# A change to a kernel

A Trainium2 kernel in raw Bass. Each change is traced through the code before it is run; then its result is given, and at the end why.

## The kernel

This version passes the check below. Parts that the changes do not touch are left out, as marked.

~~~python
from contextlib import ExitStack
import concourse.bass as bass
from concourse import mybir
F32 = mybir.dt.float32
F32R = mybir.dt.float32r
BF16 = mybir.dt.bfloat16
I32 = mybir.dt.int32
U32 = mybir.dt.uint32
I8 = mybir.dt.int8
ALU = mybir.AluOpType
ACT = mybir.ActivationFunctionType
AX = mybir.AxisListType
P = 128
NUM_HEADS = 16
# ... lines 15 to 18 left out
def wait(eng, sem, value):
    if isinstance(value, int) and value <= 0:
        return
    eng.wait_ge(sem, value)
class Chain:
    def __init__(self, eng, sem, base):
        self.eng, self.sem, self.base, self.n = eng, sem, base, 0
    def did(self, ins):
        ins.then_inc(self.sem, 1)
        self.n += 1
    def settle(self):
        self.eng.wait_ge(self.sem, self.base + self.n)
# ... lines 31 to 35 left out
def is_last(i, count):
    return isinstance(i, int) and i == count - 1
def is_first(i):
    return isinstance(i, int) and i == 0
def telephone_moe(nc, x, g, wqkv, wo, wg, we, out):
    B, S, D = x.shape
    T = B * S
    E = wg.shape[1]
    CAP = P
    KT = D // P
    H, DH = NUM_HEADS, D // NUM_HEADS
    SCALE = float(DH) ** -0.5
    NT = T // P
    TB = 4
    NB = NT // TB
# ... lines 51 to 55 left out
    assert D == 512 and E == 128 and DH == 32 and CAP == 128
    x_rows = x.rearrange("b s d -> (b s) d")
    out_rows = out.rearrange("b s d -> (b s) d")
    xa_rows = nc.dram_tensor("xa_rows", [T, D], F32, kind="Internal")
    xpx_rows = nc.dram_tensor("xpx_rows", [T, D], F32, kind="Internal")
    yb_rows = nc.dram_tensor("yb_rows", [E * CAP, D], F32, kind="Internal")
    ctx = ExitStack()
    early = ExitStack()
    with ctx:
        def sb(name, shape, dt=F32, where=ctx):
            return where.enter_context(nc.sbuf_tensor(name, shape, dt))
        def sem(name):
            return ctx.enter_context(nc.semaphore(name))
        def sems(name, n):
            return [sem(f"{name}{k}") for k in range(n)]
        wqkv_hi = sb("wqkv_hi", [P, KT, 3 * D], F32R)
        wqkv_lo = sb("wqkv_lo", [P, KT, 3 * D], F32R)
        wo_hi = sb("wo_hi", [P, KT, D], F32R)
# ... lines 74 to 80 stand in the diff
        slot2 = sb("slot2", [P, NT], I32)
        w1 = sb("w1", [P, NT])
        w2 = sb("w2", [P, NT])
        def early_sb(name, shape, dt=F32):
            return sb(name, shape, dt, early)
        tri = early_sb("tri", [P, P], BF16)
# ... lines 87 to 89 left out
        tile_no = early_sb("tile_no", [P, NT])
        lane = early_sb("lane", [P, 1])
        gvec = early_sb("gvec", [P, KT])
        wgate = early_sb("wgate", [P, KT, E])
        raw = early_sb("raw", [P, 2, KT * D])
        x1 = early_sb("x1", [P, TB, D])
        xa1 = early_sb("xa1", [P, TB, D])
        xp1 = early_sb("xp1", [P, TB, D])
        xT1 = early_sb("xT1", [P, 2, KT, P])
# ... lines 99 to 123 left out
        before = early_sb("before", [P, TB, 2 * E], BF16)
# ... lines 125 to 131 left out
        zsum = early_sb("zsum", [P, NT])
        nmax = early_sb("nmax", [P, NT])
        ga = early_sb("ga", [P, NT])
        gb = early_sb("gb", [P, NT])
        gc = early_sb("gc", [P, NT])
        wexp = early_sb("wexp", [P, EB, KT, D])
        idx_now = early_sb("idx_now", [P, EB], I32)
        rows = early_sb("rows", [P, EB, D])
        rowsT, ysb = xT1, x1
        early.close()
        q_stack = sb("q_stack", [P, 2, H, 2 * P], F32R)
        k_stack = sb("k_stack", [P, 2, H, 2 * P], F32R)
        kq_hi = sb("kq_hi", [P, 2, GRP, 2 * P], F32R)
        kq_lo = sb("kq_lo", [P, 2, GRP, 2 * P], F32R)
# ... lines 146 to 157 stand in the diff
        mx = sb("mx", [P, 2, 4])
        nmx = sb("nmx", [P, 2, 4])
        psum_row = sb("psum_row", [P, 2, 4])
        rsum = sb("rsum", [P, 2, 4])
        slot_now = sb("slot_now", [P, 2, 2], I32)
        banks = [ctx.enter_context(nc.psum_tensor(f"bank{k}", [P, 512], F32)) for k in range(8)]
        t_ps, logit_ps, pos_ps, table_ps, y_ps = banks[0:2], banks[2:4], banks[4:6], banks[6], banks[2:4]
        score_ps = [[banks[0], banks[1]], [banks[2], banks[3]]]
        pT_ps, o_ps, unit_ps = banks[4], banks[5], banks[6:8]
        const_made = sem("const_made")
        gvec_in, wgate_in, raw_in = sem("gvec_in"), sem("wgate_in"), sems("raw_in", 2)
        weights_split, raw_scaled, raw_rounded = sem("weights_split"), sem("raw_scaled"), sem("raw_rounded")
        x_in = sems("x_in", TB)
        stat_step, route_step, late_step = sem("stat_step"), sem("route_step"), sem("late_step")
        root_wanted, root_made = sem("root_wanted"), sem("root_made")
        xa_made, xn_scaled, xpx_made = sem("xa_made"), sem("xn_scaled"), sem("xpx_made")
        xa_out, xpx_out = sems("xa_out", TB), sems("xpx_out", TB)
        t_done, xT_made = sem("t_done"), sem("xT_made")
        logits_done, logits_kept, logits_ranked = sem("logits_done"), sem("logits_kept"), sem("logits_ranked")
        mask_made, pos_done, pos_read = sem("mask_made"), sem("pos_done"), sem("pos_read")
        place_made, table_done = sem("place_made"), sem("table_done")
        count_done, place2_made, table2_done = sem("count_done"), sem("place2_made"), sem("table2_done")
        ids_made, idsT_done, idx_made = sem("ids_made"), sem("idsT_done"), sem("idx_made")
        nmax_made, z_made, gate_exp = sem("nmax_made"), sem("z_made"), sem("gate_exp")
        wexp_in, rows_in, ysb_out = sems("wexp_in", EB), sems("rows_in", EB), sems("ysb_out", EB)
        idx_copied, rowsT_done, rowsT_made = sem("idx_copied"), sem("rowsT_done"), sem("rowsT_made")
        y_done, y_copied, routing_made = sem("y_done"), sem("y_copied"), sem("routing_made")
        xa3_in, acc_in, acc_out = sems("xa3_in", 2), sems("acc_in", 4), sems("acc_out", 4)
        y1_in, y2_in, slot_copied = sems("y1_in", 2), sems("y2_in", 2), sem("slot_copied")
        init3 = sem("init3")
        xT_tr, xT_hi_made, xT_split = sem("xT_tr"), sem("xT_hi_made"), sem("xT_split")
        kq_done, kq_hi_made, kq_split = sem("kq_done"), sem("kq_hi_made"), sem("kq_split")
        k_stacked, q_stacked = sem("k_stacked"), sem("q_stacked")
# ... lines 191 to 203 stand in the diff
            eng.wait_ge(routing_made, 1)
            for b in range(EB):
                eng.wait_ge(ysb_out[b], 16 * NE)
        @block.sync
        def _(sp):
            def load_x(n, j):
                sp.dma_start(x1[:, j, :], x_rows[bass.ds(n * P, P), :]).then_inc(x_in[j], 16)
            for j in range(TB):
                load_x(j, j)
            sp.dma_start(wgate[:, :, :], wg.rearrange("(p k) e -> p k e", k=KT)).then_inc(wgate_in, 16)
            sp.dma_start(gvec[:, :], g.rearrange("(p k) -> p k", k=KT)).then_inc(gvec_in, 16)
            def load_expert(e, b):
                sp.dma_start(wexp[:, b, :, :], we[bass.ds(e, 1), :, :].rearrange("e (p k) f -> p (e k) f", k=KT)).then_inc(wexp_in[b], 16)
            for b in range(EB):
                load_expert(b, b)
            def norm_body(i):
                for j in range(TB):
                    n = i * TB + j
                    wait(sp, xa_made, n + 1)
                    sp.dma_start(xa_rows[bass.ds(n * P, P), :], xa1[:, j, :]).then_inc(xa_out[j], 16)
                    wait(sp, xpx_made, n + 1)
                    sp.dma_start(xpx_rows[bass.ds(n * P, P), :], xp1[:, j, :]).then_inc(xpx_out[j], 16)
# ... lines 226 to 228 left out
            def expert_loads(i):
                for b in range(EB):
                    n = i * EB + b
                    wait(sp, y_done, n + 1)
# ... lines 233 to 236 left out
            def load_xa3(pair, h):
                sp.dma_start(xa3[:, h, :, :], xa_rows[bass.ds(pair * 2 * P, 2 * P), :].rearrange("(a p) d -> p a d", p=P)).then_inc(xa3_in[h], 16)
            def load_acc(n, slot):
                sp.dma_start(acc[:, slot, :], xpx_rows[bass.ds(n * P, P), :]).then_inc(acc_in[slot], 16)
            def stack(dst, src, done, h):
                for r in range(4):
                    for q in range(4):
                        sp.dma_start(dst[32 * r:32 * r + 32, h, q::4, :].bitcast(F32),
# ... lines 245 to 247 left out
            def stack_pair(pair, h):
                wait(sp, kq_split, pair * 8 + 4)
                wait(sp, score_done, (pair - 1) * 8 + 4)
                stack(k_stack, K_PARTS, k_stacked, h)
                wait(sp, kq_split, pair * 8 + 8)
                stack(q_stack, Q_PARTS, q_stacked, h)
            def store(n, slot):
                wait(sp, fin_done, n * 2 + 2)
                sp.dma_start(out_rows[bass.ds(n * P, P), :], acc[:, slot, :]).then_inc(acc_out[slot], 16)
            load_xa3(0, 0)
            load_xa3(1, 1)
            load_acc(0, 0)
            sp.wait_ge(init3, 2)
            stack_pair(0, 0)
            def pair_body(i, h):
# ... lines 263 to 269 stand in the diff
                        continue
                    k = i if slot > 2 * h else i + 1
                    wait(sp, acc_out[slot], k * 16)
                    load_acc(n, slot)
                if not (last and h == 1):
                    stack_pair(pair + 1, 1 - h)
                if not (is_first(i) and h == 0):
# ... lines 277 to 281 left out
            repeated(sp, NB, body)
            store(NT - 1, 3)
            for k in range(4):
                sp.wait_ge(acc_out[k], 16 * NB)
        @block.gpsimd
        def _(pool):
            gp = nc.gpsimd
            gp.memset(ident[:, :], 0.0).then_inc(const_made, 1)
# ... lines 290 to 296 stand in the diff
            gp.iota(lane[:, :], [[1, 1]], base=0, channel_multiplier=1, allow_small_or_imprecise_dtypes=True).then_inc(const_made, 1)
            gp.memset(prev_cap[:, :], -MASKED).then_inc(const_made, 1)
            gp.memset(above[:, :, :], 1).then_inc(const_made, 1)
            gp.memset(before[:, 0, :], 0.0).then_inc(const_made, 1)
            pool.wait_ge(const_made, CONSTS)
            gp.affine_select(out=ident[:, :], in_=ident[:, :], compare_op=ALU.not_equal, fill=1.0, base=0,
# ... lines 303 to 310 stand in the diff
                             pattern=[[0, 4], [1, P]], channel_multiplier=-1).then_inc(const_made, 1)
            for b in range(B):
                gp.memset(prev_cap[:, b * PER_SEQ:b * PER_SEQ + 1], MASKED).then_inc(const_made, 1)
            def load_raw(c):
                if c < KT:
                    pool.dma_start(raw[:, c % 2, 0:3 * D], wqkv.rearrange("(p k) n -> p k n", k=KT)[:, c, :]).then_inc(raw_in[c % 2], 16)
                else:
                    pool.dma_start(raw[:, c % 2, :].rearrange("p (k n) -> p k n", k=KT), wo.rearrange("(k p) n -> p k n", p=P)).then_inc(raw_in[c % 2], 16)
            def split_raw(c):
                pool.wait_ge(raw_in[c % 2], 16 * (c // 2 + 1))
                if c < KT:
                    part, hi, lo = raw[:, c % 2, 0:3 * D], wqkv_hi[:, c, :], wqkv_lo[:, c, :]
                    gp.tensor_scalar(part, part, gvec[:, c:c + 1], None, ALU.mult).then_inc(raw_scaled, 1)
                    pool.wait_ge(raw_scaled, c + 1)
                else:
                    part, hi, lo = raw[:, c % 2, :], wo_hi[:, :, :].rearrange("p k n -> p (k n)"), wo_lo[:, :, :].rearrange("p k n -> p (k n)")
                gp.tensor_copy(hi, part).then_inc(raw_rounded, 1)
                pool.wait_ge(raw_rounded, c + 1)
                gp.tensor_tensor(lo, part, hi.bitcast(F32), ALU.subtract).then_inc(weights_split, 1)
# ... lines 330 to 333 left out
            def norm_body(i):
                for j in range(TB):
# ... lines 336 to 338 left out
                    gp.tensor_tensor(xp1[:, j, :], xa1[:, j, :], ir2[:, bass.ds(n, 1)].to_broadcast([P, D]), ALU.mult).then_inc(xn_scaled, 1)
                    wait(pool, xn_scaled, n + 1)
                    gp.tensor_tensor(xp1[:, j, :], xp1[:, j, :], x1[:, j, :], ALU.add).then_inc(xpx_made, 1)
# ... lines 342 to 346 left out
            for j in range(TB):
                pool.wait_ge(xa_out[j], 16 * NB)
            pool.wait_ge(idx_made, 1)
            def expert_body(i):
                for b in range(EB):
# ... lines 352 to 354 left out
                    gp.tensor_copy(idx_now[:, b:b + 1], idx_all[:, bass.ds(n, 1)]).then_inc(idx_copied, 1)
                    wait(pool, idx_copied, n + 1)
                    apart(gp.indirect_dma_start(rows[:, b, :], None, xa_rows[:, :],
                                          bass.IndirectOffsetOnAxis(ap=idx_now[:, b:b + 1], axis=0))).then_inc(rows_in[b], 16)
            repeated(pool, NE, expert_body)
            experts_done(pool)
            gp.memset(v_sb[:, 3, :], 0.0).then_inc(init3, 1)
            gp.memset(k_stack[:, 1, :, :].bitcast(F32), 0.0).then_inc(init3, 1)
            def scale_probs(step, s):
# ... lines 364 to 374 stand in the diff
                    wait(pool, slot_copied, n * 2 + 2)
                    apart(gp.indirect_dma_start(y1[:, a, :], None, yb_rows[:, :],
                                          bass.IndirectOffsetOnAxis(ap=slot_now[:, a, 0:1], axis=0))).then_inc(y1_in[a], 16)
                    apart(gp.indirect_dma_start(y2[:, a, :], None, yb_rows[:, :],
# ... lines 379 to 385 stand in the diff
            [("v", 0, 0), ("v", 0, 1)],
            [("wo", 0, 0), ("wo", 0, 1)],
# ... lines 388 to 396 stand in the diff
                return not (is_last(i, NB) and h == 1)
# ... lines 398 to 404 stand in the diff
            n = pair * 2 - 1 if a == 1 else pair * 2
            return n * 2 + c
        CONSUMED = {"xT": xT_split, "kq": kq_split, "v": v_made, "wo": fin_done}
# ... lines 408 to 414 stand in the diff
                n = i * TB + j
                wait(pe, xa_made, n + 1)
                wait(pe, xT_made, n - 1)
                for k in range(KT):
                    ins = nc.tensor.transpose(t_ps[j % 2][:, k * P:(k + 1) * P], strided(xa1[:, j, :], k), ident[:, :])
                ins.then_inc(t_done, 1)
            def logits(i, j):
# ... lines 422 to 424 left out
                for k in range(KT):
                    ins = mm(logit_ps[j % 2][:, 0:E], xT1[:, j % 2, k, :], wgate[:, k, :], start=(k == 0), stop=(k == KT - 1))
                ins.then_inc(logits_done, 1)
            def positions(i, j):
# ... lines 429 to 431 left out
                mm(pos_ps[j % 2][:, 0:2 * E], tri[:, :], mask[:, j, :], start=True, stop=False)
                mm(pos_ps[j % 2][:, 0:2 * E], ones[:, :], before[:, j, :], start=False, stop=True).then_inc(pos_done, 1)
# ... lines 434 to 452 left out
            mm(pos_ps[0][:, 0:2 * E], ones[:, :], before[:, 0, :], start=True, stop=True).then_inc(count_done, 1)
# ... lines 454 to 458 left out
            nc.tensor.transpose(pos_ps[1][:, 0:P], ids[:, :], ident[:, :]).then_inc(idsT_done, 1)
            def rows_transposed(n, b, i):
                wait(pe, rows_in[b], i * 16 + 16)
                wait(pe, rowsT_made, n - 1)
                for k in range(KT):
                    ins = nc.tensor.transpose(t_ps[b % 2][:, k * P:(k + 1) * P], strided(rows[:, b, :], k), ident[:, :])
                ins.then_inc(rowsT_done, 1)
            def expert_product(n, b, i):
# ... lines 467 to 469 left out
                for k in range(KT):
                    ins = mm(y_ps[b % 2][:, :], rowsT[:, b % 2, k, :], wexp[:, b, k, :], start=(k == 0), stop=(k == KT - 1))
                ins.then_inc(y_done, 1)
            rows_transposed(0, 0, 0)
            def expert_body(i):
                for b in range(EB):
                    n = i * EB + b
                    if not (is_last(i, NE) and b == EB - 1):
# ... lines 478 to 481 left out
            pe.wait_ge(weights_split, KT + 1)
            def half(u):
                return unit_ps[u % 2][:, 0:256]
            def split_product(dst, left_hi, left_lo, right_hi, right_lo, done):
                for k in range(KT):
                    for p, (a, b) in enumerate(((left_hi, right_hi), (left_hi, right_lo), (left_lo, right_hi))):
                        ins = mm(dst, a(k), b(k), start=(k == 0 and p == 0), stop=(k == KT - 1 and p == 2))
                ins.then_inc(done, 1)
            def run_unit(unit, u, pair, h):
                kind, a, c = unit
                n = pair * 2 - 1 if a == 1 else pair * 2
                dst = half(u)
# ... lines 494 to 505 stand in the diff
                elif kind == "v":
                    col = 2 * D + c * 256
                    split_product(dst, lambda k: xT_hi[:, k, a * P:(a + 1) * P], lambda k: xT_lo[:, k, a * P:(a + 1) * P],
                                  lambda k: wqkv_hi[:, k, col:col + 256], lambda k: wqkv_lo[:, k, col:col + 256], v_done)
                else:
                    wait(pe, oT_split, n + 1)
                    col = c * 256
                    split_product(dst, lambda k: oT_hi[:, k, :], lambda k: oT_lo[:, k, :],
# ... lines 514 to 517 left out
            def scores(i, h, s):
# ... lines 519 to 521 left out
                step, a, grp = pair * 8 + s, s // 4, s % 4
# ... lines 523 to 525 left out
                wait(pe, probs_made, step - 1)
                dst_prev, dst_cur = score_ps[s % 2]
                for hh in range(4):
                    head = grp * 4 + hh
                    q_part = q_stack[:, h, head, a * P:(a + 1) * P]
                    k_prev = k_stack[:, h, head, 0:P] if a == 1 else k_stack[:, 1 - h, head, P:2 * P]
                    mm(dst_cur[:, hh * P:(hh + 1) * P], q_part, k_stack[:, h, head, a * P:(a + 1) * P], start=True, stop=True)
                    ins = mm(dst_prev[:, hh * P:(hh + 1) * P], q_part, k_prev, start=True, stop=True)
                ins.then_inc(score_done, 1)
            def values(i, h, s):
                if s == -1:
                    if is_first(i) and h == 0:
                        return
                    i, h, s = (i, 0, 7) if h == 1 else (i - 1, 1, 7)
                step, a, grp = (i * 2 + h) * 8 + s, s // 4, s % 4
                n = (i * 2 + h) * 2 + a
# ... lines 542 to 559 stand in the diff
            held = [None, None]
            def run_units(units, pair, h, i):
                for u, unit in units:
                    if not unit_exists(unit, i, h):
                        continue
                    if held[u % 2] is not None:
                        wait(pe, *held[u % 2])
                    run_unit(unit, u, pair, h)
                    held[u % 2] = (CONSUMED[unit[0]], unit_index(unit, pair) + 1)
            body_of[0] = -1
            run_units(list(enumerate(PROJECTION)), -1, 1, -1)
            pe.wait_ge(init3, 2)
            scores(0, 0, 0)
            scores(0, 0, 1)
# ... lines 574 to 589 stand in the diff
            for unit in (("wo", 1, 0), ("wo", 1, 1)):
                u = unit[2]
                wait(pe, *held[u % 2])
                run_unit(unit, u, NP, 0)
                held[u % 2] = (CONSUMED[unit[0]], unit_index(unit, NP) + 1)
        @block.scalar
        def _(act):
            sc = nc.scalar
            def roots(i):
                for r in range(2):
                    wait(act, root_wanted, i * 2 + r + 1)
                    sc.activation(root[:, :], ve[:, :], ACT.Sqrt).then_inc(root_made, 1)
            def front(i):
                for j in range(TB):
# ... lines 604 to 606 left out
                    sc.activation(xT1[:, j % 2, :, :], t_ps[j % 2][:, :], ACT.Copy).then_inc(xT_made, 1)
# ... lines 608 to 610 left out
            def keep(i, j):
# ... lines 612 to 615 left out
                sc.activation(logit_now[:, j, :], logit_ps[j % 2][:, 0:E], ACT.Copy).then_inc(logits_kept, 1)
# ... lines 617 to 624 left out
            act.wait_ge(logits_kept, NT)
            def sums(i):
                for j in range(TB):
# ... lines 628 to 632 left out
                    sc.activation(junk_z[:, j % 2, :], logit_all[:, bass.ds(n, 1), :], ACT.Exp, bias=nmax[:, bass.ds(n, 1)],
                                  scale=ir2[:, bass.ds(n, 1)], accum_out=zsum[:, bass.ds(n, 1)]).then_inc(z_made, 1)
            repeated(act, NB, sums)
            sc.activation(gb[:, :], ga[:, :], ACT.Exp).then_inc(gate_exp, 1)
            def expert_body(i):
                for b in range(EB):
# ... lines 639 to 641 left out
                    sc.activation(ysb[:, b, :], y_ps[b % 2][:, :], ACT.Copy).then_inc(y_copied, 1)
                    wait(act, y_copied, n + 1)
                    act.dma_start(yb_rows[bass.ds(n * P, P), :], ysb[:, b, :]).then_inc(ysb_out[b], 16)
            repeated(act, NE, expert_body)
            experts_done(act)
            def half(u):
                return unit_ps[u % 2][:, 0:256]
            def read_unit(unit, u, pair):
                kind, a, c = unit
# ... lines 651 to 657 stand in the diff
                        wait(act, (k_stacked, q_stacked)[a], (pair + 1) * 256)
                    sc.activation(kq_hi[:, a, c, :], half(u), ACT.Copy).then_inc(kq_hi_made, 1)
# ... lines 660 to 666 stand in the diff
                sc.activation(oT_hi[:, :, :], o_ps[:, :], ACT.Copy).then_inc(oT_hi_made, 1)
            h_now = [0]
            def v_slot(pair, a):
                return 2 * (1 - h_now[0]) + a
            def exps(i, h, s):
                if s >= 8:
                    i, h, s = (i, 1, s - 8) if h == 0 else (i + 1, 0, s - 8)
                step = (i * 2 + h) * 8 + s
                wait(act, nmx_made, step + 1)
                wait(act, pT_done, step - 1)
                for hh in range(4):
                    ins = sc.activation(probs[:, s % 2, hh * P:(hh + 1) * P], score_ps[s % 2][1][:, hh * P:(hh + 1) * P], ACT.Exp,
                                        bias=nmx[:, s % 2, hh:hh + 1], scale=SCALE,
                                        accum_out=psum_row[:, s % 2, hh:hh + 1])
                ins.then_inc(probs_made, 1)
            h_now[0] = 1
            for u, unit in enumerate(PROJECTION):
                read_unit(unit, u, -1)
            exps(0, 0, 0)
            exps(0, 0, 1)
            def body(i):
                for h in range(2):
# ... lines 689 to 701 stand in the diff
            repeated(act, NB, body)
            read_o(NT - 1)
        @block.vector
        def _(dve):
            ve_ = nc.vector
            STATS, ROUTE = 20, 24
            def newton(chain, y, v):
                chain.settle()
                chain.did(ve_.scalar_tensor_tensor(tmp4[:, :], y[:, :], -0.5, y[:, :], ALU.mult, ALU.mult))
                chain.settle()
                chain.did(ve_.tensor_tensor(tmp4[:, :], tmp4[:, :], v[:, :], ALU.mult))
                chain.settle()
                chain.did(ve_.scalar_tensor_tensor(y[:, :], tmp4[:, :], 1.5, y[:, :], ALU.add, ALU.mult))
            def stats(i):
# ... lines 716 to 740 left out
                for j in range(TB):
# ... lines 742 to 745 left out
                    ve_.tensor_scalar(xa1[:, j, :], x1[:, j, :], mv[:, j, 0:1], comb[:, j:j + 1], ALU.subtract, ALU.mult).then_inc(xa_made, 1)
# ... lines 747 to 750 left out
            def route(i):
# ... lines 752 to 779 left out
                for j in range(TB):
                    n = i * TB + j
                    wait(dve, pos_done, n + 1)
                    chain.did(ve_.scalar_tensor_tensor(junk[:, j, :], pos_ps[j % 2][:, 0:E], 1.0, mask[:, j, 0:E], ALU.mult, ALU.mult,
                                                       accum_out=loc4[:, 0, j:j + 1]))
                    chain.settle()
                    ve_.scalar_tensor_tensor(junk[:, j, :], pos_ps[j % 2][:, E:2 * E], 1.0, mask[:, j, E:2 * E], ALU.mult, ALU.mult,
                                             accum_out=loc4[:, 1, j:j + 1]).then_inc(pos_read, 1)
                wait(dve, pos_read, (i + 1) * TB)
                for j in range(TB):
                    n = i * TB + j
                    ve_.tensor_scalar(place[:, j, 0:CAP], iota_row[:, :], loc4[:, 0, j:j + 1], lane[:, :], ALU.is_equal, ALU.mult)
                    ve_.tensor_scalar(place[:, j, CAP:2 * CAP], iota_row[:, :], loc4[:, 0, j:j + 1], tile_no[:, bass.ds(n, 1)],
                                      ALU.is_equal, ALU.mult).then_inc(place_made, 1)
                chain.did(ve_.tensor_copy(loc1[:, now], loc4[:, 0, :]))
                chain.did(ve_.tensor_copy(rank2[:, now], loc4[:, 1, :]))
# ... lines 796 to 802 stand in the diff
                    stats(i + 1)
                route(i)
            repeated(dve, NB, norm_body)
            dve.wait_ge(count_done, 1)
            late = Chain(dve, late_step, 0)
            late.did(ve_.tensor_copy(count1[:, :], pos_ps[0][:, 0:E]))
            late.did(ve_.tensor_tensor(gc[:, :], l2[:, :], l1[:, :], ALU.subtract))
            ve_.scalar_tensor_tensor(nmax[:, :], l1[:, :], -1.0, ir2[:, :], ALU.mult, ALU.mult).then_inc(nmax_made, 1)
            late.settle()
            ve_.tensor_tensor(ga[:, :], gc[:, :], ir2[:, :], ALU.mult).then_inc(nmax_made, 1)
            BASE = late.n
            def second_places(i):
                chain = Chain(dve, late_step, i * 3 * TB + BASE)
                for j in range(TB):
                    n = i * TB + j
                    chain.did(ve_.scalar_tensor_tensor(junk[:, j, :], iota_row[:, :], e2[:, bass.ds(n, 1)], count1[:, :],
                                                       ALU.is_equal, ALU.mult, accum_out=base2[:, bass.ds(n, 1)]))
# ... lines 820 to 824 left out
                for j in range(TB):
                    n = i * TB + j
                    if is_first(i):
                        wait(dve, table_done, NT)
# ... lines 829 to 831 left out
                    ve_.tensor_scalar(place[:, j, CAP:2 * CAP], iota_row[:, :], loc2[:, bass.ds(n, 1)], tile_no[:, bass.ds(n, 1)],
                                      ALU.is_equal, ALU.mult).then_inc(place2_made, 1)
                chain.settle()
            repeated(dve, NB, second_places)
            dve.wait_ge(table2_done, NT)
# ... lines 837 to 842 left out
            def expert_body(i):
                for b in range(EB):
# ... lines 845 to 847 left out
                    ve_.tensor_copy(rowsT[:, b % 2, :, :], t_ps[b % 2][:, :].rearrange("p (k c) -> p k c", k=KT)).then_inc(rowsT_made, 1)
            repeated(dve, NE, expert_body)
            dve.wait_ge(z_made, NT)
            dve.wait_ge(gate_exp, 1)
            def step(ins):
# ... lines 853 to 855 left out
            step(ve_.tensor_tensor(gb[:, :], gb[:, :], ga[:, :], ALU.mult))
            step(ve_.tensor_tensor(gc[:, :], ga[:, :], gb[:, :], ALU.add))
            step(ve_.tensor_scalar(gc[:, :], gc[:, :], GATE_EPS, None, ALU.max))
            step(ve_.reciprocal(zsum[:, :], gc[:, :]))
            step(ve_.tensor_tensor(zsum[:, :], zsum[:, :], ir2[:, :], ALU.mult))
            for gate, e, loc, weight, slot in ((ga, e1, loc1, w1, slot1), (gb, e2, loc2, w2, slot2)):
                step(ve_.tensor_tensor(gate[:, :], gate[:, :], zsum[:, :], ALU.mult))
                step(ve_.tensor_scalar(gc[:, :], loc[:, :], float(CAP), None, ALU.is_lt))
                step(ve_.tensor_tensor(weight[:, :], gate[:, :], gc[:, :], ALU.mult))
                step(ve_.tensor_scalar(gc[:, :], loc[:, :], float(CAP - 1), None, ALU.min))
                step(ve_.scalar_tensor_tensor(gate[:, :], e[:, :], float(CAP), gc[:, :], ALU.mult, ALU.add))
                step(ve_.tensor_copy(slot[:, :], gate[:, :]))
            ve_.memset(tmp4[:, :], 0.0).then_inc(routing_made, 1)
            experts_done(dve)
            def half(u):
                return unit_ps[u % 2][:, 0:256]
            def read_unit(unit, u, pair):
                kind, a, c = unit
# ... lines 874 to 882 stand in the diff
                elif kind == "wo":
                    wait(dve, h_done, idx + 1)
                    slot = (2 * h_now[0] + (0 if a == 0 else -1)) % 4
                    cols = slice(c * 256, (c + 1) * 256)
                    ve_.tensor_tensor(acc[:, slot, cols], half(u), acc[:, slot, cols], ALU.add).then_inc(fin_done, 1)
            h_now = [0]
            MERGE = 2 * 16 + 4
            def merge(i, h, s, chain):
                if s >= 8:
                    i, h, s = (i, 1, s - 8) if h == 0 else (i + 1, 0, s - 8)
                step, a = (i * 2 + h) * 8 + s, s // 4
                prev, cur = score_ps[s % 2]
                wait(dve, score_done, step + 1)
                if h == 0 and a == 0:
                    chain.did(ve_.tensor_scalar(prev[:, :], prev[:, :], prev_cap[:, bass.ds(i, 1)], None, ALU.min))
                    chain.settle()
                chain.did(apart(ve_.copy_predicated(cur[:, :], above[:, :, :], prev[:, :])))
                chain.settle()
                wait(dve, probs_made, step - 1)
# ... lines 902 to 913 stand in the diff
                step = (i * 2 + h) * 8 + s
                wait(dve, probs_made, step + 1)
                wait(dve, probs_scaled, step - 1)
                ve_.reciprocal(rsum[:, s % 2, :], psum_row[:, s % 2, :]).then_inc(rsum_made, 1)
            def split_o(n):
                wait(dve, oT_hi_made, n + 1)
                ve_.tensor_tensor(oT_lo[:, :, :], o_ps[:, :].rearrange("p (k c) -> p k c", k=KT), oT_hi[:, :, :].bitcast(F32),
                                  ALU.subtract).then_inc(oT_split, 1)
            def combine(n, a, slot, i):
                k = i
                wait(dve, acc_in[slot], k * 16 + 16)
                rounds = k * 2 + (slot // 2) + 1
                wait(dve, y1_in[a], rounds * 16)
                wait(dve, y2_in[a], rounds * 16)
                ve_.scalar_tensor_tensor(acc[:, slot, :], y1[:, a, :], w1[:, bass.ds(n, 1)], acc[:, slot, :], ALU.mult, ALU.add).then_inc(comb_step, 1)
                wait(dve, comb_step, n * 2 + 1)
                ve_.scalar_tensor_tensor(acc[:, slot, :], y2[:, a, :], w2[:, bass.ds(n, 1)], acc[:, slot, :], ALU.mult, ALU.add).then_inc(comb_step, 1)
            for u, unit in enumerate(PROJECTION):
                read_unit(unit, u, -1)
# ... lines 933 to 935 left out
            invert_sums(0, 0, 0)
            FIRST = chain.n
            def body(i):
                chain = Chain(dve, merge_step, i * MERGE + FIRST)
                for h in range(2):
# ... lines 941 to 960 stand in the diff
                                read_unit(unit, u, pair)
                            u += 1
                if not is_last(i, NB):
                    assert chain.n == MERGE, chain.n
# ... lines 965 to 971 stand in the diff
_INS = ["L0_attn_x", "L0_attn_g", "L0_attn_Wqkv", "L0_attn_Wo", "L0_ffn_wg", "L0_ffn_we"]
def kernel(**inputs):
    import numpy as np
    from concourse import bacc
    from concourse.bass_utils import run_bass_kernel_spmd
    nc = bacc.Bacc("TRN2", target_bir_lowering=False, num_devices=1)
    arrays, args = {}, []
    for name in _INS:
        a = np.ascontiguousarray(inputs[name])
        arrays[f"in_{name}"] = a
        args.append(nc.dram_tensor(f"in_{name}", a.shape, mybir.dt.from_np(a.dtype), kind="ExternalInput").ap())
    out = nc.dram_tensor("out", arrays["in_L0_attn_x"].shape, F32, kind="ExternalOutput").ap()
# ... lines 984 to 986 left out
~~~

## The check

Each version is built for the chip and then run in the instruction-level simulator with its race detector on. The run must end, and the outputs must be finite and agree with the reference within bounds. A version can fail by a data race, a semaphore race, a deadlock, NaN or inf, wrong values, a read of memory that it has not written, or a refusal by the build. The simulator fills memory that was never written with NaN and refuses most reads of bytes that still belong to an earlier tile.

## Change 1, to the kernel above

~~~diff
--- before.py
+++ after.py
@@ -74,7 +74,6 @@
         wo_lo = sb("wo_lo", [P, KT, D], F32R)
         ident = sb("ident", [P, P])
         above = sb("above", [P, 4, P], I8)
-        keep_cur = sb("keep_cur", [P, 4 * P], BF16)
         keep_prev = sb("keep_prev", [P, 4 * P], BF16)
         prev_cap = sb("prev_cap", [P, NB])
         slot1 = sb("slot1", [P, NT], I32)
@@ -146,12 +145,13 @@
         xT_hi = sb("xT_hi", [P, KT, 2 * P], F32R)
         xT_lo = sb("xT_lo", [P, KT, 2 * P], F32R)
         v_sb = sb("v_sb", [P, 4, D])
+        v_change = sb("v_change", [P, 2, D])
         xa3 = sb("xa3", [P, 2, 2, D])
         acc = sb("acc", [P, 4, D])
         y1 = sb("y1", [P, 2, D])
         y2 = sb("y2", [P, 2, D])
         probs = sb("probs", [P, 2, 4 * P])
-        pT_cur = sb("pT_cur", [P, 2, 4 * P])
+        pT_all = sb("pT_all", [P, 2, 4 * P])
         pT_prev = sb("pT_prev", [P, 2, 4 * P])
         oT_hi = sb("oT_hi", [P, KT, P], F32R)
         oT_lo = sb("oT_lo", [P, KT, P], F32R)
@@ -191,13 +191,14 @@
         v_done, v_made = sem("v_done"), sem("v_made")
         score_done, merge_step, nmx_made = sem("score_done"), sem("merge_step"), sem("nmx_made")
         probs_made, pT_done, pT_made = sem("probs_made"), sem("pT_done"), sem("pT_made")
+        pT_copied, v_changed = sem("pT_copied"), sem("v_changed")
         rsum_made, probs_scaled, pv_done = sem("rsum_made"), sem("probs_scaled"), sem("pv_done")
         oT_hi_made, oT_split = sem("oT_hi_made"), sem("oT_split")
         h_done, comb_step, fin_done = sem("h_done"), sem("comb_step"), sem("fin_done")
         block = ctx.enter_context(nc.Block())
         def strided(ap, k):
             return ap.rearrange("p (c k) -> p k c", k=KT)[:, k, :]
-        CONSTS = 12
+        CONSTS = 11
         def apart(ins):
             return ins.wait_op(const_made, CONSTS, "sem-ge")
         def experts_done(eng):
@@ -263,7 +264,7 @@
                 pair = i * 2 + h
                 last = is_last(i, NB)
                 if not (last and h == 0 or last and h == 1):
-                    wait(sp, xT_tr, pair * 4 + 4)
+                    wait(sp, xT_tr, pair * 2 + 2)
                     load_xa3(pair + 2, h)
                 for n, slot in ((pair * 2 + 1, (2 * h + 1) % 4), (pair * 2 + 2, (2 * h + 2) % 4)):
                     if last and h == 1 and slot == 0:
@@ -290,7 +291,6 @@
             gp.memset(tri[:, :], 1.0).then_inc(const_made, 1)
             gp.memset(ones[:, :], 1.0).then_inc(const_made, 1)
             gp.memset(zeros[:, :], 0.0).then_inc(const_made, 1)
-            gp.memset(keep_cur[:, :], 1.0).then_inc(const_made, 1)
             gp.memset(keep_prev[:, :], 1.0).then_inc(const_made, 1)
             gp.iota(iota_row[:, :], [[1, P]], base=0, channel_multiplier=0, allow_small_or_imprecise_dtypes=True).then_inc(const_made, 1)
             gp.iota(tile_no[:, :], [[1, NT]], base=0, channel_multiplier=0, allow_small_or_imprecise_dtypes=True).then_inc(const_made, 1)
@@ -303,8 +303,6 @@
                              pattern=[[-1, P]], channel_multiplier=1).then_inc(const_made, 1)
             gp.affine_select(out=tri[:, :], in_=tri[:, :], compare_op=ALU.is_gt, fill=0.0, base=0,
                              pattern=[[1, P]], channel_multiplier=-1).then_inc(const_made, 1)
-            gp.affine_select(out=keep_cur[:, :], in_=keep_cur[:, :], compare_op=ALU.is_ge, fill=0.0, base=0,
-                             pattern=[[0, 4], [1, P]], channel_multiplier=-1).then_inc(const_made, 1)
             gp.affine_select(out=keep_prev[:, :], in_=keep_prev[:, :], compare_op=ALU.is_gt, fill=0.0, base=0,
                              pattern=[[0, 4], [-1, P]], channel_multiplier=1).then_inc(const_made, 1)
             gp.affine_select(out=above[:, :, :], in_=above[:, :, :], compare_op=ALU.is_gt, fill=0.0, base=0,
@@ -364,11 +362,22 @@
                 wait(pool, rsum_made, step + 1)
                 part = probs[:, s % 2, :].rearrange("p (h c) -> p h c", h=4)
                 gp.tensor_tensor(part, part, rsum[:, s % 2, :].unsqueeze(2).to_broadcast([P, 4, P]), ALU.mult).then_inc(probs_scaled, 1)
+            def mask_probs(step, s):
+                wait(pool, pT_copied, step + 1)
+                gp.tensor_tensor(pT_prev[:, s % 2, :], pT_all[:, s % 2, :], keep_prev[:, :], ALU.mult).then_inc(pT_made, 1)
+            def change_values(n, j):
+                wait(pool, v_made, n * 2 + 2)
+                wait(pool, pv_done, n * 4 - 4)
+                gp.tensor_tensor(v_change[:, j % 2, :], v_sb[:, (j - 1) % 4, :], v_sb[:, j, :], ALU.subtract).then_inc(v_changed, 1)
+            scale_probs(0, 0)
             def gather_body(i):
                 for j in range(TB):
                     n, a = i * TB + j, j % 2
+                    change_values(n, j)
                     for grp in range(4):
-                        scale_probs(n * 4 + grp, grp)
+                        if not (is_last(i, NB) and j == TB - 1 and grp == 3):
+                            scale_probs(n * 4 + grp + 1, grp + 1)
+                        mask_probs(n * 4 + grp, grp)
                     wait(pool, comb_step, (n - 1) * 2)
                     gp.tensor_copy(slot_now[:, a, 0:1], slot1[:, bass.ds(n, 1)]).then_inc(slot_copied, 1)
                     gp.tensor_copy(slot_now[:, a, 1:2], slot2[:, bass.ds(n, 1)]).then_inc(slot_copied, 1)
@@ -379,7 +388,7 @@
                                           bass.IndirectOffsetOnAxis(ap=slot_now[:, a, 1:2], axis=0))).then_inc(y2_in[a], 16)
             repeated(pool, NB, gather_body)
         SCHEDULE = [
-            [("xT", 0, 0), ("xT", 0, 1), ("xT", 1, 0), ("xT", 1, 1), ("kq", 0, 0)],
+            [("xT", 0, 0), ("xT", 1, 0), ("kq", 0, 0)],
             [("kq", 0, 1), ("kq", 0, 2), ("kq", 0, 3)],
             [("kq", 1, 0), ("kq", 1, 1), ("kq", 1, 2)],
             [("kq", 1, 3), ("wo", 1, 0), ("wo", 1, 1)],
@@ -388,9 +397,10 @@
             [("v", 1, 0)],
             [("v", 1, 1)],
         ]
+        AHEAD = 2
         UNITS = [u for step in SCHEDULE for u in step]
         PROJECTION = [u for u in UNITS if u[0] in ("xT", "kq", "v")]
-        assert len(UNITS) == 20
+        assert len(UNITS) == 18
         def unit_exists(unit, i, h):
             kind, a, _ = unit
             if kind in ("xT", "kq", "v"):
@@ -398,7 +408,9 @@
             return not (a == 1 and is_first(i) and h == 0)
         def unit_index(unit, pair):
             kind, a, c = unit
-            if kind == "xT" or kind == "v":
+            if kind == "xT":
+                return pair * 2 + 2 + a
+            if kind == "v":
                 return pair * 4 + 4 + 2 * a + c
             if kind == "kq":
                 return pair * 8 + 8 + 4 * a + c
@@ -408,7 +420,7 @@
         @block.tensor
         def _(pe):
             mm = nc.tensor.matmul
-            pe.wait_ge(const_made, CONSTS + 5)
+            pe.wait_ge(const_made, CONSTS + 4)
             pe.wait_ge(wgate_in, 16)
             mm(table_ps[:, 0:2 * CAP], zeros[:, 0:P], zeros[:, :], start=True, stop=True)
             def transposes(i, j):
@@ -494,12 +506,12 @@
                 if kind == "xT":
                     if (a, c) == (0, 0):
                         wait(pe, xa3_in[1 - h], unit_rounds(pair, h))
-                    for k in range(2):
-                        ins = nc.tensor.transpose(dst[:, k * P:(k + 1) * P], strided(xa3[:, 1 - h, a, :], 2 * c + k), ident[:, :])
+                    for k in range(KT):
+                        ins = nc.tensor.transpose(unit_ps[u % 2][:, k * P:(k + 1) * P], strided(xa3[:, 1 - h, a, :], k), ident[:, :])
                     ins.then_inc(xT_tr, 1)
                 elif kind == "kq":
                     if (a, c) == (0, 0):
-                        wait(pe, xT_split, pair * 4 + 8)
+                        wait(pe, xT_split, pair * 2 + 4)
                     col = (D if a == 0 else 0) + c * P
                     split_product(dst, lambda k: wqkv_hi[:, k, col:col + P], lambda k: wqkv_lo[:, k, col:col + P],
                                   lambda k: xT_hi[:, k, :], lambda k: xT_lo[:, k, :], kq_done)
@@ -542,18 +554,18 @@
                 slot = 2 * h + a
                 wait(pe, pT_made, step + 1)
                 if grp == 0:
-                    wait(pe, v_made, n * 2 + 2)
+                    wait(pe, v_changed, n + 1)
                     wait(pe, oT_split, n)
-                for probs_T, v_slot, first in ((pT_cur, slot, True), (pT_prev, (slot - 1) % 4, False)):
+                for probs_T, v_part, first in ((pT_all, v_sb[:, slot, :], True), (pT_prev, v_change[:, a, :], False)):
                     for hh in range(4):
                         head = grp * 4 + hh
-                        ins = mm(o_ps[32 * hh:32 * hh + 32, grp * P:(grp + 1) * P], v_sb[:, v_slot, head * DH:(head + 1) * DH],
+                        ins = mm(o_ps[32 * hh:32 * hh + 32, grp * P:(grp + 1) * P], v_part[:, head * DH:(head + 1) * DH],
                                  probs_T[:, s % 2, hh * P:(hh + 1) * P], start=first, stop=not first, tile_position=(0, 32 * hh))
                 ins.then_inc(pv_done, 1)
             def probs_transposed(i, h, s):
                 step = (i * 2 + h) * 8 + s
                 wait(pe, probs_scaled, step + 1)
-                wait(pe, pT_made, step)
+                wait(pe, pT_copied, step)
                 for hh in range(4):
                     ins = nc.tensor.transpose(pT_ps[:, hh * P:(hh + 1) * P], probs[:, s % 2, hh * P:(hh + 1) * P], ident[:, :])
                 ins.then_inc(pT_done, 1)
@@ -574,16 +586,19 @@
             def body(i):
                 body_of[0] = i
                 if not is_first(i):
-                    for u in (18, 19):
+                    for u in (16, 17):
                         held[u % 2] = (CONSUMED[UNITS[u][0]], unit_index(UNITS[u], i * 2 - 1) + 1)
                 for h in range(2):
                     pair, u = i * 2 + h, 0
                     for s in range(8):
+                        ahead = AHEAD if s == 0 else 0
+                        units = list(enumerate(SCHEDULE[s], u))
+                        run_units(units[:ahead], pair, h, i)
                         if not (is_last(i, NB) and h == 1 and s >= 6):
                             scores(i, h, s + 2)
                         values(i, h, s - 1)
                         probs_transposed(i, h, s)
-                        run_units(list(enumerate(SCHEDULE[s], u)), pair, h, i)
+                        run_units(units[ahead:], pair, h, i)
                         u += len(SCHEDULE[s])
             repeated(pe, NB, body)
             values(NB - 1, 1, 7)
@@ -651,7 +666,7 @@
                 idx = unit_index(unit, pair)
                 if kind == "xT":
                     wait(act, xT_tr, idx + 1)
-                    sc.activation(xT_hi[:, 2 * c:2 * c + 2, a * P:(a + 1) * P], half(u), ACT.Copy).then_inc(xT_hi_made, 1)
+                    sc.activation(xT_hi[:, :, a * P:(a + 1) * P], unit_ps[u % 2][:, :], ACT.Copy).then_inc(xT_hi_made, 1)
                 elif kind == "kq":
                     wait(act, kq_done, idx + 1)
                     if c == 0:
@@ -660,7 +675,13 @@
                 elif kind == "v":
                     wait(act, v_done, idx + 1)
                     slot = v_slot(pair, a)
+                    wait(act, v_changed, pair * 2 + 2 + a - 2)
                     sc.activation(v_sb[:, slot, c * 256:(c + 1) * 256], half(u), ACT.Copy).then_inc(v_made, 1)
+            def copy_pT(i, h, s):
+                step = (i * 2 + h) * 8 + s
+                wait(act, pT_done, step + 1)
+                wait(act, pv_done, step - 1)
+                sc.activation(pT_all[:, s % 2, :], pT_ps[:, :], ACT.Copy).then_inc(pT_copied, 1)
             def read_o(n):
                 wait(act, pv_done, n * 4 + 4)
                 wait(act, h_done, n * 2)
@@ -689,13 +710,19 @@
                     h_now[0] = h
                     pair, u = i * 2 + h, 0
                     for s in range(8):
+                        ahead = AHEAD if s == 0 else 0
+                        for unit in SCHEDULE[s][:ahead]:
+                            if unit_exists(unit, i, h):
+                                read_unit(unit, u, pair)
+                            u += 1
                         if s == 0 and not (is_first(i) and h == 0):
                             read_o(pair * 2 - 1)
                         if s == 4:
                             read_o(pair * 2)
+                        copy_pT(i, h, s)
                         if not (is_last(i, NB) and h == 1 and s >= 6):
                             exps(i, h, s + 2)
-                        for unit in SCHEDULE[s]:
+                        for unit in SCHEDULE[s][ahead:]:
                             if unit_exists(unit, i, h):
                                 read_unit(unit, u, pair)
                             u += 1
@@ -796,7 +823,7 @@
                 wait(dve, place_made, (i + 1) * TB)
                 chain.settle()
                 assert chain.n == ROUTE, chain.n
-            dve.wait_ge(const_made, CONSTS + 5 + B)
+            dve.wait_ge(const_made, CONSTS + 4 + B)
             stats(0)
             def norm_body(i):
                 if not is_last(i, NB):
@@ -874,9 +901,9 @@
                 idx = unit_index(unit, pair)
                 if kind == "xT":
                     wait(dve, xT_hi_made, idx + 1)
-                    part = slice(2 * c, 2 * c + 2), slice(a * P, (a + 1) * P)
-                    ve_.tensor_tensor(xT_lo[:, part[0], part[1]], half(u).rearrange("p (k c) -> p k c", k=2),
-                                      xT_hi[:, part[0], part[1]].bitcast(F32), ALU.subtract).then_inc(xT_split, 1)
+                    cols = slice(a * P, (a + 1) * P)
+                    ve_.tensor_tensor(xT_lo[:, :, cols], unit_ps[u % 2][:, :].rearrange("p (k c) -> p k c", k=KT),
+                                      xT_hi[:, :, cols].bitcast(F32), ALU.subtract).then_inc(xT_split, 1)
                 elif kind == "kq":
                     wait(dve, kq_hi_made, idx + 1)
                     ve_.tensor_tensor(kq_lo[:, a, c, :], half(u), kq_hi[:, a, c, :].bitcast(F32), ALU.subtract).then_inc(kq_split, 1)
@@ -902,12 +929,6 @@
                 chain.did(ve_.tensor_reduce(mx[:, s % 2, :], cur[:, :].rearrange("p (h c) -> p h c", h=4), AX.X, ALU.max))
                 chain.settle()
                 ve_.tensor_scalar(nmx[:, s % 2, :], mx[:, s % 2, :], -SCALE, None, ALU.mult).then_inc(nmx_made, 1)
-            def keep_keys(i, h, s):
-                step = (i * 2 + h) * 8 + s
-                wait(dve, pT_done, step + 1)
-                wait(dve, pv_done, step - 1)
-                ve_.tensor_tensor(pT_cur[:, s % 2, :], pT_ps[:, :], keep_cur[:, :], ALU.mult)
-                ve_.tensor_tensor(pT_prev[:, s % 2, :], pT_ps[:, :], keep_prev[:, :], ALU.mult).then_inc(pT_made, 1)
             def invert_sums(i, h, s):
                 if s == 8:
                     i, h, s = (i, 1, 0) if h == 0 else (i + 1, 0, 0)
@@ -941,20 +962,24 @@
                     h_now[0] = h
                     pair, u = i * 2 + h, 0
                     for s in range(8):
+                        ahead = AHEAD if s == 0 else 0
+                        for unit in SCHEDULE[s][:ahead]:
+                            if unit_exists(unit, i, h):
+                                read_unit(unit, u, pair)
+                            u += 1
                         if not (is_last(i, NB) and h == 1 and s == 7):
                             invert_sums(i, h, s + 1)
                         if not (is_last(i, NB) and h == 1 and s >= 6):
                             merge(i, h, s + 2, chain)
-                        keep_keys(i, h, s)
                         if s == 0 and not (is_first(i) and h == 0):
                             split_o(pair * 2 - 1)
                         if s == 4:
                             split_o(pair * 2)
-                        if s == 2 and not (is_first(i) and h == 0):
-                            combine(pair * 2 - 1, 1, (2 * h - 1) % 4, i if h else i - 1)
                         if s == 4:
                             combine(pair * 2, 0, 2 * h, i)
-                        for unit in SCHEDULE[s]:
+                        if s == 6:
+                            combine(pair * 2 + 1, 1, 2 * h + 1, i)
+                        for unit in SCHEDULE[s][ahead:]:
                             if unit_exists(unit, i, h):
                                 if unit[0] == "wo":
                                     wait(dve, comb_step, (pair * 2 - (1 if unit[1] else 0)) * 2 + 2)
@@ -965,7 +990,6 @@
             repeated(dve, NB, body)
             h_now[0] = 0
             split_o(NT - 1)
-            combine(NT - 1, 1, 3, NB - 1)
             for unit in (("wo", 1, 0), ("wo", 1, 1)):
                 wait(dve, comb_step, NT * 2)
                 read_unit(unit, unit[2], NP)
~~~

### Trace

1. Hunks in order:
- `keep_cur` (1024 bytes per partition) goes. `v_change` [P,2,D] (4096 bytes) arrives. `pT_cur` becomes `pT_all`.
- Semaphores `pT_copied` and `v_changed` are new. CONSTS goes 12 to 11.
- SP: the `xT_tr` wait becomes `pair * 2 + 2`.
- Pool: `keep_cur` memset and select go. `mask_probs`, `change_values` and an early `scale_probs(0, 0)` arrive; the loop scales one step ahead.
- SCHEDULE: two xT units instead of four, AHEAD = 2, 18 units, new xT index.
- PE: const wait +4, four transposes per xT unit over a whole bank of `unit_ps`, `values` uses `v_change`, `probs_transposed` waits on `pT_copied`, held units are 16 and 17, and units run ahead at s = 0.
- ACT: whole-bank xT read, a `v_changed` wait, `copy_pT`, units ahead.
- DVE: const wait +4, whole-bank xT split, `keep_keys` gone, the odd tile's `combine` moved from s = 2 of the next pair to s = 6 of its own, the tail `combine` gone.

2. Space. Late buffers, taking GRP as 4 (`q::4`, c in 0..3): stacks 65536, kq 16384, xT 8192, v_sb 8192, v_change 4096, xa3 8192, acc 8192, y1 and y2 8192, probs 4096, pT 8192, oT 4096, small ones 144; sum 143504. Lasting: wqkv 49152, wo 16384, ident 512, above 512, keep_prev 1024; sum 67584. The total is 211088 plus about 17 bytes per NT. The Trainium skill's SBUF page gives about 208 KiB usable, 212992 bytes. About 1900 remain, enough for NT up to roughly 100, apart from padding. NT is not printed, so this closes as likely fitting.

3. Constants. One memset and one select go: CONSTS 12 to 11, and the second-stage counts 5 to 4. The DVE wait `CONSTS + 4 + B` matches. Closed.

4. Value algebra. Old: P·keep_cur·v_cur + P·keep_prev·v_prev. New: P·v_cur + P·keep_prev·(v_prev − v_cur). The masks are complementary (`is_ge` against `is_gt`), so these are equal. Each head's `start=True` product is followed by its `start=False` product on the same columns and quadrant. The other heads write other quadrants, and an earlier group's columns already hold finished sums. Closed.

5. Who writes `v_change` first, and from what? `change_values(0, 0)` reads `v_sb[:, 3]` and `v_sb[:, 0]`. Slot 3 comes from the Pool memset with `init3`. The preceding `scale_probs(0, 0)` waits for `rsum_made` 1, which follows `scores(0, 0, 0)`, issued after `pe.wait_ge(init3, 2)`. Slot 0 is covered by `v_made` 2. Reuse of half j % 2 waits `pv_done` 4n − 4, the end of tile n − 2. Closed.

6. Could ACT overwrite `v_sb` too soon? For tile m it waits `v_changed` m − 2, so changes 0 to m − 3 are done, including both Pool reads of tile m − 4. PE's reads of m − 4 precede the v product on PE, and the tensor engine page says matmuls complete in program order. Closed.

7. `pT_all` half s % 2: `copy_pT` waits `pv_done` step − 1, so step − 2 is consumed, and with it the Pool mask read, since `values` waited for `pT_made`. `pT_ps` is freed by `wait(pe, pT_copied, step)`. ACT alone reads that bank. Closed.

8. xT counts. Pair −1 gives indices 0 and 1; kq waits `pair * 2 + 4` = 2. For pair 1 the kq wait is 6 and its indices are 4, 5. SP before loading pair + 2 waits 2·pair + 2: pair 0 needs 2, pair 1 needs 4, both correct. UNITS rows are 3, 3, 3, 3, 2, 2, 1, 1, so 16 and 17 are the two v units of tile a = 1, matching the held list. Whole-bank use is covered by `held[u % 2]`.

9. Do the units ahead at s = 0 block? PE puts the transposes before `scores(2)`; ACT and DVE read them first in the same order. They need only `xa3_in` and the held v units, which ACT read at the end of the previous pair. Closed.

10. Question: can the Pool stream reach each gather before DVE needs it? Pool, pair 0, after `scale(0)`:
n = 0: change(0), scale(1), mask(0), scale(2), mask(1), scale(3), mask(2), scale(4), mask(3), gathers of tile 0.
n = 1: change(1), scale(5), mask(4), scale(6), mask(5), scale(7), mask(6), scale(8), mask(7), gathers of tile 1.
Each `scale_probs(step)` has `wait(pool, rsum_made, step + 1)`.
DVE: the prologue `invert_sums(0, 0, 0)` gives `rsum_made` = 1, and trip s runs `invert_sums(i, h, s + 1)`, so after trip s's call the value is s + 2.

11. Tile 0: `combine(pair * 2, 0, ...)` at s = 4 waits `y1_in[0]` 16. Its gather follows scale(4), needing `rsum_made` 5, which DVE gave at s = 3, and mask(3), which needs PE's and ACT's s = 3 work. The Pool `comb_step` wait for n = 0 is skipped. This combine is met.

12. Tile 1: at s = 6 DVE has called `invert_sums(0, 0, 7)`, so `rsum_made` = 8. It then runs `combine(pair * 2 + 1, 1, 2 * h + 1, i)`: slot 1, k = 0, rounds = 0 + 0 + 1, so `wait(dve, y1_in[a], rounds * 16)` with a = 1 asks for 16. The only increment of `y1_in[1]` to 16 is the tile 1 gather, behind `scale_probs(n * 4 + grp + 1, grp + 1)` with n = 1, grp = 3: step 8, waiting `rsum_made` 9. The guard `not (is_last(i, NB) and j == TB - 1 and grp == 3)` removes only the final one; here j = 1.

13. Could `rsum_made` 9 arrive otherwise? Its increment is the reciprocal in `invert_sums`, and step 8's call is `invert_sums(i, h, 8)` at s = 7, later on DVE than the blocked combine. The DVE stream cannot pass its own wait. Pool waits for DVE's s = 7, and DVE at s = 6 waits for the gather Pool has not issued. The old placement, at s = 2 of the next pair, had neither the look-ahead scale before the gather nor the combine before step 8. The cycle does not depend on timing.

14. Weighing. The v, pT and xT handshakes close, and space is tight but appears to fit. The fault is certain in the first pair: DVE in `combine(1, ...)` on `y1_in[1]`, Pool in `scale_probs(8, 4)` on `rsum_made` 9. PE and ACT then run dry. No race or wrong value was found on the way there. The forecast is a hang.

Verdict before the run: it deadlocks (chance of passing: 3 in 100).

### Result

The version deadlocked.

~~~text
DeadlockException: Deadlock detected!
simulate(): machine quiescent with 44 timeline(s) still parked — deadlock:
  core 0 I-2430: parked on SemWait { wait: SyncWait { sync_type: semaphore, id: 190, ant_name: Some("v_made"), wait_mode: sem_ge_imm, wait_value: Some(8), wait_reg: None }, receive_overhead_ns: 29 }
  core 0 I-326: parked on SemWait { wait: SyncWait { sync_type: semaphore, id: 186, ant_name: Some("kq_split"), wait_mode: sem_ge_imm, wait_value: Some(20), wait_reg: None }, receive_overhead
~~~

## Trying a fix

Steps 12 and 13 found it. With DVE held in `combine`, ACT parks at `exps` step 9 before reading v(1,1), so PE's held wait wants `v_made` 8; SP's `stack_pair(2)` wants `kq_split` 20. The message is cut there. Tile gathers must precede the next tile's scaling.

~~~diff
--- before.py
+++ after.py
@@ -376,5 +376,5 @@
                     change_values(n, j)
                     for grp in range(4):
-                        if not (is_last(i, NB) and j == TB - 1 and grp == 3):
+                        if grp < 3:
                             scale_probs(n * 4 + grp + 1, grp + 1)
                         mask_probs(n * 4 + grp, grp)
@@ -387,4 +387,6 @@
                     apart(gp.indirect_dma_start(y2[:, a, :], None, yb_rows[:, :],
                                           bass.IndirectOffsetOnAxis(ap=slot_now[:, a, 1:2], axis=0))).then_inc(y2_in[a], 16)
+                    if not (is_last(i, NB) and j == TB - 1):
+                        scale_probs(n * 4 + 4, 4)
             repeated(pool, NB, gather_body)
         SCHEDULE = [
~~~

The tile 1 gather now needs only `mask_probs(7, 3)`: ACT's `copy_pT` of step 7 stands before `exps` of step 9, and scaling step 7 needs `rsum_made` 8, already given at s = 6. Step 8 is scaled once, after the gather, so counts and space stay. Later pairs repeat this order, and the last tile needs no further scaling. The left-out waits in `scores` and a race hidden behind the hang remain as risks; passing looks likely. Chance of passing: 85 in 100.

The patched version passed the check.

The pass confirms that the patch cures the hang in the simulator; the patched version was not run on a chip. It gives up one overlap: each next tile's first scaling now follows `mask_probs` and the gathers, while look-ahead within a tile stays. "needs only `mask_probs(7, 3)`" is false: `wait(pool, slot_copied, n * 2 + 2)` also precedes the gather. "must precede" is too strong: a combine after step 8's `invert_sums` would also break the cycle.

## Why change 1 failed

A stream cannot pass its own wait, so nothing in front of a producer may need what its consumer's stream issues after the consumer. The rule comes from the code's in-order streams. Before the change, Pool scaled only a tile's own four groups ahead of its gathers, and DVE combined an odd tile at s = 2 of the next pair. The cycle needs no particular timing, so a chip would hang as well.

The trace in hindsight. Steps 10, 12 and 13 decided it and hold. Step 14 says only that PE and ACT run dry; it does not derive the waits that the message prints. Step 2 rested on an unprinted NT and an inferred GRP. The built program shows that the failing version fitted, and the patched version keeps the same buffers. The pass supports the closings on `v_change`, `pT_all` and the xT counts in the simulator; it settles nothing about a chip.

To carry over. When a change moves a consumer earlier on one engine or adds look-ahead work ahead of its producer on another, write out both streams and check that no wait before the producer needs, directly or through a third engine, an increment issued after the consumer.
